# A change to a kernel

A Trainium2 kernel in raw Bass. Each change is traced through the code before it is run; then its result is given, and at the end why.

## The inputs

The reference program's inputs, by name, type and shape:

~~~text
x: float32 [6250, 256]
src: int32 [200000]
dst: int32 [200000]
L0_gnn_W: float32 [256, 256]
L0_gnn_b: float32 [256]
L0_mix_ln1_g: float32 [256]
L0_mix_ln1_b: float32 [256]
L0_mix_Wx: float32 [256, 256]
L0_mix_bx: float32 [256]
L0_mix_Wq: float32 [32, 4]
L0_mix_Wk: float32 [32, 4]
L0_mix_Wv: float32 [32, 32]
L0_mix_Wo: float32 [256, 256]
L0_mix_bo: float32 [256]
L0_mix_ln2_g: float32 [256]
L0_mix_ln2_b: float32 [256]
L0_mix_W1: float32 [256, 1024]
L0_mix_b1: float32 [1024]
L0_mix_W2: float32 [1024, 256]
L0_mix_b2: float32 [256]
L0_ffn_Wg: float32 [256, 8]
L0_ffn_bg: float32 [8]
L0_ffn_W1: float32 [8, 256, 1024]
L0_ffn_b1: float32 [8, 1024]
L0_ffn_W2: float32 [8, 1024, 256]
L0_ffn_b2: float32 [8, 256]
~~~

## The kernel

This version passes the check below. Parts that the changes do not touch are left out, as marked.

~~~python
from contextlib import ExitStack
import numpy as np
import concourse.bass as bass
from concourse import mybir
F32 = mybir.dt.float32
I32 = mybir.dt.int32
U32 = mybir.dt.uint32
BF16 = mybir.dt.bfloat16
ALU = mybir.AluOpType
ACT = mybir.ActivationFunctionType
X = mybir.AxisListType.X
P = 128
K = 4
R = 8
BATCH = 7
TM = 256
EPS = 1e-5
NO_NODE = 1 << 20
APART = 1 << 21
RSQRT_SEED = 0x5F3759DF
def tiles_of(n_nodes):
    tiles = -(-n_nodes // P)
    return -(-tiles // BATCH) * BATCH
def groups_of(n_edges):
    groups = -(-n_edges // (P * K))
    return -(-groups // R) * R
def row(t, i):
    return t[:, bass.ds(i, 1), :].rearrange("p o c -> p (o c)")
def col(t, i):
    return t[:, bass.ds(i, 1)]
def slot_free(b, i):
    return b * BATCH + (i + 1 if i or BATCH % 2 == 0 else 2)
class Steps:
    def __init__(self, engine, semaphore):
        self.engine, self.semaphore, self.n = engine, semaphore, 0
    def __call__(self, instruction):
        self.n += 1
        instruction.then_inc(self.semaphore, 1)
        self.engine.wait_ge(self.semaphore, self.n)
    def restart(self):
        self.engine.sem_clear(self.semaphore)
        self.n = 0
def build(nc, n_nodes, x, edges, dst_line, dst_next, gnn_W, gnn_b, ln1_g, ln1_b, Wx, bx, Wq, Wk, Wv, Wo, bo,
          ln2_g, ln2_b, W1, b1, W2, b2, Wg, bg, EW1, Eb1, EW2, Eb2, out):
    T = x.shape[0] // P
    NP = T * P
    C = x.shape[1]
    CC = C // P
    NG = edges.shape[0]
    F = W1.shape[1]
    FC = F // P
    DH, KR = Wq.shape
    H = C // DH
    QK = H * KR
    NX = EW1.shape[0]
    CAP = NP + TM
    MT = (2 * NP + NX * (TM - 1)) // TM
    MT += MT % 2
    HALVES = TM // P
    NI = -(-NP // TM)
    GP = NG // R
    NB = T // BATCH
    LAST = n_nodes - (T - 1) * P
    PAD_TILES = [t for t in range(T) if n_nodes - t * P < P]
    table = nc.dram_tensor("xn_table", [NP, C], F32, kind="Internal").ap()
    regions = nc.dram_tensor("expert_rows", [NX * CAP + TM, C + 1], F32, kind="Internal").ap()
    answers = nc.dram_tensor("expert_answers", [2 * NP, C], F32, kind="Internal").ap()
    ctx = ExitStack()
    with ctx:
        def sb(name, shape, dt=F32, scope=ctx):
            return scope.enter_context(nc.sbuf_tensor(name, shape, dt))
        def sem(name):
            return ctx.enter_context(nc.semaphore(name))
# ... lines 74 to 77 left out
        ident = sb("ident", [P, P])
        ones_b = sb("ones_b", [P, P], BF16)
        eb1 = sb("eb1", [P, NX * FC])
        route_i = sb("route_i", [P, 2 * MT + NX], I32)
        late = ExitStack()
        ew1 = sb("ew1", [P, 2, CC, F], scope=late)
        ew2 = sb("ew2", [P, 2, FC, C], scope=late)
        eb1_t = sb("eb1_t", [P, 2, FC], scope=late)
        eb2_t = sb("eb2_t", [P, 2, C], scope=late)
        xrow = sb("xrow", [P, 2, HALVES, C + 1], scope=late)
        xcol = sb("xcol", [P, CC, TM], scope=late)
        hid = sb("hid", [P, FC, TM], scope=late)
        ans = sb("ans", [P, 2, HALVES, C], scope=late)
        home = sb("home", [P, 2, HALVES], I32, scope=late)
        back = sb("back", [P, 2, 2, BATCH, C], scope=late)
        late.close()
        early = ExitStack()
# ... lines 95 to 97 left out
        below = sb("below", [R, T, GP], scope=scan)
        nbelow = sb("nbelow", [R, T], scope=scan)
        first_i = sb("first_i", [R, GP], I32, scope=scan)
        first = sb("first", [R, GP], scope=scan)
        scan.close()
        G = sb("G", [P, R, K, C + 1], scope=early)
# ... lines 104 to 117 left out
        lane = sb("lane", [P, P], scope=early)
# ... lines 119 to 121 left out
        before = sb("before", [P, P], BF16, scope=early)
        padneg = sb("padneg", [P, 1], scope=early)
        region8 = sb("region8", [P, NX + 1], scope=early)
        wrong = sb("wrong", [P, 1], scope=early)
        fsum = sb("fsum", [P, 1], scope=early)
        ones_f = sb("ones_f", [P, P], scope=early)
        bounds = sb("bounds", [P, T + 3], I32, scope=early)
        mlane = sb("mlane", [P, MT], scope=early)
        nlane = sb("nlane", [P, NI], scope=early)
        filler = sb("filler", [P, C + 1], scope=early)
        setup = ExitStack()
# ... lines 133 to 155 left out
        zrow = sb("zrow", [P, C + 1], BF16, scope=setup)
        iot = sb("iot", [P, P], I32, scope=setup)
        tok_i = sb("tok_i", [P, T], I32, scope=setup)
        mlane_i = sb("mlane_i", [P, MT], I32, scope=setup)
        pcol_i = sb("pcol_i", [P, 2], I32, scope=setup)
        stats7 = sb("stats7", [P, BATCH, 6], scope=setup)
        mvb = sb("mvb", [P, BATCH, 2], scope=setup)
# ... lines 163 to 170 left out
        tiles = ExitStack()
# ... lines 172 to 196 left out
        rs1 = sb("rs1", [P, 1], scope=tiles)
        cnt = sb("cnt", [P, 4, NX], scope=tiles)
        many = sb("many", [P, NX, NI], scope=tiles)
        base9 = sb("base9", [P, NX + 1], scope=tiles)
        done = sb("done", [P, MT, NX + 1], scope=tiles)
        mrow = sb("mrow", [P, 3, MT], scope=tiles)
        tiles.close()
        early.close()
        bank = [ctx.enter_context(nc.psum_tensor(f"bank{i}", [P, 512], F32)) for i in range(8)]
        names = """weights_loaded blocks_loaded edges_scanned heads_zeroed pool_ready
# ... lines 207 to 215 left out
            z3_done z3_transposed z3T_copied gates_done picks_done ranks_done places_done scattered
            scatters_begun gathers_begun answers_begun
            y_done taken_done picks_counted tables_done filled
            rows_transposed rows_copied expert_y answer_done weights_done
            out_done out_stored""".split()
        S = {n: sem(n) for n in names}
        x_in = [sem(f"x_in{b}") for b in range(NB)]
        edge_in = [sem(f"edge_in{r}") for r in range(R)]
        gathered = [sem(f"gathered{r}") for r in range(R)]
        hidden = [sem(f"hidden{i}") for i in range(FC // 2)]
        gelued = [sem(f"gelued{i}") for i in range(FC // 2)]
        expert_in = [sem(f"expert_in{j}") for j in range(2)]
        expert_out = [sem(f"expert_out{j}") for j in range(2)]
        back_in = [sem(f"back_in{b}") for b in range(2)]
        N_WEIGHTS = 17
        block = ctx.enter_context(nc.Block())
        @block.sync
        def _(sp):
# ... lines 234 to 239 left out
            sp.dma_start(first_i[:], edges[:, 0:1, K:K + 1].rearrange("(r g) a b -> r (g a b)", r=R),
                         allow_slow_non_contiguous=True).then_inc(S["edges_scanned"], 16)
            for tile, src in ((wx, Wx), (wo, Wo), (gw, gnn_W), (w1, W1), (w2, W2), (wg, Wg)):
                sp.dma_start(tile[:], src.rearrange("(c p) n -> p c n", p=P)).then_inc(S["weights_loaded"], 16)
# ... lines 244 to 251 left out
            sp.dma_start(eb1[:].rearrange("p (e c) -> p e c", e=NX), Eb1.rearrange("e (c p) -> p e c", p=P),
                         allow_slow_non_contiguous=True).then_inc(S["weights_loaded"], 16)
            sp.wait_ge(S["heads_zeroed"], 1)
            for h in range(H):
# ... lines 256 to 260 left out
                sp.dma_start(table[b * BATCH * P:(b + 1) * BATCH * P, :].rearrange("(t p) c -> p t c", p=P),
                             xn[:, b * BATCH:(b + 1) * BATCH, :]).then_inc(S["table_stored"], 16)
            sp.wait_ge(S["bounds_done"], 1)
            laps = sp.value_load(bounds[0:1, T + 2:T + 3], min_val=1, max_val=T)
            with sp.Fori(0, laps) as lap:
                with sp.Fori(0, NG // R) as b:
                    for r in range(R):
                        sp.wait_ge(S["groups_free"], lap * NG + b * R + (r + 1))
                        sp.dma_start(edge[:, r, :], edges[bass.ds(b * R + r, 1), :, :]
                                     .rearrange("o p k -> (o p) k")).then_inc(edge_in[r], 16)
            def load_expert(i, j):
                expert = sp.value_load(route_i[0:1, bass.ds(i, 1)], min_val=0, max_val=NX - 1)
                start = sp.value_load(route_i[0:1, bass.ds(i + MT, 1)], min_val=0, max_val=NX * CAP)
                sp.dma_start(xrow[:, j, :, :], regions[bass.ds(start, TM), :]
                             .rearrange("(h p) c -> p h c", p=P)).then_inc(expert_in[j], 16)
                sp.dma_start(ew1[:, j, :, :], EW1[bass.ds(expert, 1), :, :]
                             .rearrange("o (c p) f -> p (o c) f", p=P)).then_inc(expert_in[j], 16)
                sp.dma_start(ew2[:, j, :, :], EW2[bass.ds(expert, 1), :, :]
                             .rearrange("o (c p) f -> p (o c) f", p=P)).then_inc(expert_in[j], 16)
                sp.dma_start(eb1_t[:, j, :], eb1[:, bass.ds(expert * FC, FC)]).then_inc(expert_in[j], 16)
                sp.dma_start(eb2_t[:, j, :], Eb2[bass.ds(expert, 1), :].rearrange("o c -> (o c)")
                             .partition_broadcast(P)).then_inc(expert_in[j], 16)
            sp.wait_ge(S["tables_done"], 1)
            for e in range(NX):
                start = sp.value_load(route_i[0:1, 2 * MT + e:2 * MT + e + 1], min_val=0, max_val=NX * CAP)
                for h in range(HALVES):
                    sp.dma_start(regions[bass.ds(start + h * P, P), :], filler[:]).then_inc(S["filled"], 16)
            for h in range(HALVES):
                sp.dma_start(regions[NX * CAP + h * P:NX * CAP + (h + 1) * P, :], filler[:]).then_inc(S["filled"], 16)
            sp.wait_ge(S["filled"], 16 * HALVES * (NX + 1))
            sp.wait_ge(S["scattered"], 32 * T)
            for j in range(2):
                load_expert(j, j)
            with sp.Fori(1, MT // 2) as pair:
                for j in range(2):
                    sp.wait_ge(S["answer_done"], pair * 2 + j)
                    load_expert(pair * 2 + j, j)
            for j in range(2):
                sp.wait_ge(expert_out[j], 16 * HALVES * (MT // 2))
            for b in range(NB):
                if b >= 2:
                    sp.wait_ge(S["out_done"], 2 * BATCH * (b - 1))
# ... lines 303 to 307 left out
        def _(pool):
            nc.gpsimd.iota(iot[:], pattern=[[1, P]], base=0, channel_multiplier=0)
            nc.gpsimd.iota(pcol_i[:, 0:1], pattern=[[0, 1]], base=0, channel_multiplier=1)
            nc.gpsimd.iota(tok_i[:], pattern=[[P, T]], base=0, channel_multiplier=1)
            nc.gpsimd.iota(mlane_i[:], pattern=[[1, MT]], base=0, channel_multiplier=0)
            nc.gpsimd.iota(hmask_i[:], pattern=[[1, H], [0, DH]], base=0, channel_multiplier=0)
            nc.gpsimd.memset(heads[:], 0.0).then_inc(S["heads_zeroed"], 1)
            nc.gpsimd.memset(taken[:], 0.0)
            nc.gpsimd.memset(zero[:], 0.0)
# ... lines 317 to 320 left out
            nc.gpsimd.memset(filler[:, 0:C], 0.0)
            nc.gpsimd.memset(filler[:, C:C + 1], float(2 * NP)).then_inc(S["pool_ready"], 1)
            def scatter(s):
                pool.wait_ge(S["places_done"], s + 1)
                pool.sem_inc(S["scatters_begun"], 1)
                for k in range(2):
                    pool.indirect_dma_start(out=regions[:, :],
                                            out_offset=bass.IndirectOffsetOnAxis(ap=place_i[:, k:k + 1], axis=0),
                                            in_=sent[:, k, :], in_offset=None).then_inc(S["scattered"], 16)
            pool.wait_ge(S["bounds_done"], 1)
            nc.gpsimd.memset(G[:, :, :, C:C + 1], 1.0).then_inc(S["ring_has_ones"], 1)
            laps = pool.value_load(bounds[0:1, T + 2:T + 3], min_val=1, max_val=T)
            next_tile = pool.alloc_register("next_tile")
            its_end = pool.alloc_register("its_end")
            pool.reg_mov(next_tile, 0)
            pool.reg_load(its_end, bounds[0:1, 2:3])
            pool.wait_ge(S["table_stored"], 16 * NB)
            def fill_ring(b, blocks, first):
                for r in range(R):
                    pool.wait_ge(edge_in[r], blocks * 16)
                    pool.sem_inc(S["gathers_begun"], 1)
                    for k in range(K):
                        pool.indirect_dma_start(
                            out=G[:, r, k, 0:C], out_offset=None, in_=table[:, :],
                            in_offset=bass.IndirectOffsetOnAxis(ap=edge[:, r, k:k + 1], axis=0)
                        ).then_inc(gathered[r], 16)
                    if r > 0:
                        pool.wait_ge(gathered[r - 1], blocks * (16 * K))
                    elif not first:
                        pool.wait_ge(gathered[R - 1], b * (16 * K))
                    pool.sem_inc(S["groups_ready"], 1)
                with pool.While(lambda: pool.snap(its_end) < blocks * R - 1):
                    scatter(pool.snap(next_tile, min_val=0, max_val=T - 1))
                    pool.reg_add(next_tile, next_tile, 1)
                    pool.reg_load(its_end, bounds[0:1, bass.ds(pool.snap(next_tile, min_val=0, max_val=T - 1) + 2, 1)])
            fill_ring(0, 1, True)
            with pool.Fori(1, laps * (NG // R)) as b:
                fill_ring(b, pool.snap(b + 1), False)
            pool.wait_ge(gathered[R - 1], laps * (NG // R) * (16 * K))
            pool.sem_inc(S["groups_ready"], 1)
            with pool.Fori(pool.snap(next_tile, min_val=0, max_val=T - 1), T) as s:
                scatter(s)
            with pool.Fori(0, MT // 2) as pair:
                for j in range(2):
                    pool.wait_ge(S["answer_done"], pair * 2 + (j + 2))
                    pool.sem_inc(S["answers_begun"], 1)
                    for h in range(HALVES):
                        pool.indirect_dma_start(out=answers[:, :],
                                                out_offset=bass.IndirectOffsetOnAxis(ap=home[:, j, h:h + 1], axis=0),
                                                in_=ans[:, j, h, :], in_offset=None,
                                                bounds_check=2 * NP - 1, oob_is_err=False
                                                ).then_inc(expert_out[j], 16)
        @block.vector
        def _(dve):
            v = nc.vector
# ... lines 376 to 393 left out
            def bc(ap, shape):
                return ap.to_broadcast(shape)
# ... lines 396 to 427 left out
            step(v.tensor_copy(rep[:, 0, :, :], bc(lncol[:, 1, :].unsqueeze(2), [P, CC, P])))
            v.tensor_copy(rep[:, 1, :, :], bc(lncol[:, 4, :].unsqueeze(2), [P, CC, P])).then_inc(S["columns_repeated"], 1)
            dve.wait_ge(S["bounds_counted"], 1)
            step(v.tensor_scalar(gl[:, 0, :], bank[0][:, 0:T], -1.0, 0.0, ALU.add, ALU.max))
# ... lines 432 to 435 left out
            step(v.scalar_tensor_tensor(gl[:, 0, :], gl[:, 1, :], fsum[:], gl[:, 0, :], ALU.mult, ALU.add))
            step(v.tensor_copy(bounds[:, 1:T + 1], gl[:, 0, :]))
            step(v.memset(bounds[:, 0:1], 0))
            step(v.memset(bounds[:, T + 1:T + 2], 1 << 30))
            step(v.tensor_scalar(wrong[:], fsum[:], float(APART), None, ALU.mult))
            step(v.tensor_scalar(tbase[:, 1, :], tbase[:, 0, :], wrong[:], None, ALU.add))
            step(v.tensor_copy(tbase[:, 1, 0:1], tbase[:, 0, 0:1]))
            v.tensor_scalar(bounds[:, T + 2:T + 3], fsum[:], float(T - 1), 1.0, ALU.mult, ALU.add
                            ).then_inc(S["bounds_done"], 1)
            dve.wait_ge(S["wx_transposed"], 1)
            for i in range(CC):
# ... lines 447 to 518 left out
            def visit(t, u, nodes):
                dve.wait_ge(S["groups_ready"], u + 2)
                for pair in range(K // 2):
                    dve.wait_ge(S["onehot_used"], (u + t) * 2 + (pair + 1))
                    for k in (2 * pair, 2 * pair + 1):
                        ins = v.tensor_scalar(onehot[:, k, :], nodes, row(edge, u % R)[:, K + k:K + k + 1], None,
                                              ALU.is_equal)
                    ins.then_inc(S["onehot_done"], 1)
# ... lines 527 to 577 left out
            def finish(t, tp1):
                dve.wait_ge(S["y_done"], tp1)
                step(v.tensor_tensor(row(acc, t), bank[4][:, 0:C], part[:], ALU.add))
            def tile(t, tp1, earlier):
                step.restart()
                attention(t, tp1)
                edges_of(t)
                mean(t)
                if earlier != "none":
                    if earlier == "some":
                        dve.wait_ge(S["scattered"], (t - 1) * 32)
                    route(dve.snap(t - 1) if earlier == "some" else 0, t)
                finish(t, tp1)
            dve.wait_ge(S["attend_copied"], 1)
            tile(0, 1, "none")
            tile(1, 2, "first")
            with dve.Fori(2, T) as t:
                tile(t, dve.snap(t + 1), "some")
            step.restart()
            dve.wait_ge(S["scattered"], (T - 1) * 32)
            route(T - 1, T)
            dve.wait_ge(S["picks_counted"], 1)
# ... lines 600 to 603 left out
            step(v.tensor_reduce(n_tiles, many[:], X, ALU.add))
            step(v.tensor_tensor_scan(ends, ones_f[:, 0:NX], n_tiles, 0.0, ALU.mult, ALU.add))
            step(v.tensor_tensor(starts, ends, n_tiles, ALU.subtract))
            step(v.tensor_copy(base9[:], region8[:]))
            step(v.scalar_tensor_tensor(base9[:, 0:NX], starts, -float(TM), region8[:, 0:NX], ALU.mult, ALU.add))
            step(v.tensor_tensor(done[:, :, 0:NX], bc(ends.unsqueeze(1), [P, MT, NX]),
                                 bc(mlane[:].unsqueeze(2), [P, MT, NX]), ALU.is_le))
            expert, alive, start = (mrow[:, i, :] for i in range(3))
            step(v.tensor_reduce(expert, done[:, :, 0:NX], X, ALU.add))
            step(v.tensor_tensor(done[:], bc(lane[:, 0:NX + 1].unsqueeze(1), [P, MT, NX + 1]),
                                 bc(expert.unsqueeze(2), [P, MT, NX + 1]), ALU.is_equal))
            step(v.tensor_tensor(done[:], done[:], bc(base9[:].unsqueeze(1), [P, MT, NX + 1]), ALU.mult))
            step(v.tensor_reduce(start, done[:], X, ALU.add))
            step(v.tensor_scalar(alive, expert, float(NX), float(TM), ALU.is_lt, ALU.mult))
            step(v.tensor_tensor(alive, alive, mlane[:], ALU.mult))
            step(v.tensor_tensor(start, start, alive, ALU.add))
            step(v.tensor_scalar(expert, expert, float(NX - 1), None, ALU.min))
            step(v.tensor_copy(route_i[:, 0:MT], expert))
            step(v.tensor_copy(route_i[:, MT:2 * MT], start))
            v.tensor_tensor(route_i[:, 2 * MT:], region8[:, 0:NX], count, ALU.add).then_inc(S["tables_done"], 1)
            dve.sem_inc(S["answer_done"], 1)
            def add_bias(pair, pairs, first):
                for j in range(2):
                    dve.wait_ge(expert_in[j], pairs * 80)
                    if not first:
                        dve.wait_ge(expert_out[j], pair * (16 * HALVES))
                    v.tensor_copy(home[:, j, :], xrow[:, j, :, C])
                    dve.wait_ge(S["expert_y"], pair * 2 + (j + 1))
                    for h in range(HALVES):
                        ins = v.tensor_tensor(ans[:, j, h, :], bank[4 + h][:, 0:C], eb2_t[:, j, :], ALU.add)
                    ins.then_inc(S["answer_done"], 1)
            add_bias(0, 1, True)
            with dve.Fori(1, MT // 2) as pair:
                add_bias(pair, dve.snap(pair + 1), False)
            dve.wait_ge(S["weights_done"], 1)
            step.restart()
            step(v.tensor_scalar(wgt[:, 0, :], wgt[:, 1, :], 1.0, None, ALU.add))
# ... lines 641 to 652 left out
        def _(act):
# ... lines 654 to 667 left out
            def tile(t, tp1, routed):
                act.wait_ge(S["q_transposed"], tp1)
                a.activation(qT[0:QK, :], bank[1][0:QK, C:C + P], ACT.Copy).then_inc(S["qT_copied"], 1)
                act.wait_ge(S["z2_transposed"], tp1)
                a.activation(z2T[:].rearrange("p c q -> p (c q)"), bank[1][:, 0:C], ACT.Copy).then_inc(S["z2T_copied"], 1)
                for fc in range(FC):
                    if fc == 0:
                        act.wait_ge(S["hidden_a"], tp1)
                    if fc == FC // 2:
                        act.wait_ge(S["hidden_b"], tp1)
                    ins = a.activation(hT[:, fc, :], bank[5 + fc // 4][:, fc % 4 * P:(fc % 4 + 1) * P], ACT.Gelu,
                                       bias=b1f[:, fc:fc + 1])
                    if fc == FC // 2 - 1:
                        ins.then_inc(S["gelu_a"], 1)
                ins.then_inc(S["gelu_b"], 1)
                if routed:
                    gate(t)
                act.wait_ge(S["agg_transposed"], tp1)
                a.activation(aggT[:].rearrange("p c q -> p (c q)"), bank[7][:, 0:C], ACT.Copy).then_inc(S["aggT_copied"], 1)
            def gate(n):
                act.wait_ge(S["z3_transposed"], n)
                a.activation(z3T[:].rearrange("p c q -> p (c q)"), bank[3][:, 0:C], ACT.Copy).then_inc(S["z3T_copied"], 1)
            act.wait_ge(S["attend_copied"], 1)
            tile(0, 1, False)
            with act.Fori(1, T) as t:
                tile(t, act.snap(t + 1), True)
            gate(T)
            act.wait_ge(S["tables_done"], 1)
            a.activation(wgt[:, 1, :], gap[:], ACT.Exp).then_inc(S["weights_done"], 1)
            def copy_rows(n):
                act.wait_ge(S["rows_transposed"], n)
                a.activation(xcol[:].rearrange("p c q -> p (c q)"), bank[6][:], ACT.Copy).then_inc(S["rows_copied"], 1)
            def gelus(j, n):
                for fc in range(FC):
                    if fc % 2 == 0:
                        act.wait_ge(hidden[fc // 2], n)
                    ins = a.activation(hid[:, fc, :], bank[fc // 2][:, fc % 2 * TM:(fc % 2 + 1) * TM], ACT.Gelu,
                                       bias=eb1_t[:, j, fc:fc + 1])
                    if fc % 2:
                        ins.then_inc(gelued[fc // 2], 1)
            copy_rows(1)
            with act.Fori(0, MT // 2 - 1) as pair:
                for j in range(2):
                    n = act.snap(pair * 2 + (j + 1))
                    gelus(j, n)
                    copy_rows(n + 1)
            gelus(0, MT - 1)
            copy_rows(MT)
            gelus(1, MT)
            for b in range(NB):
                act.wait_ge(S["out_done"], 2 * BATCH * (b + 1))
                act.dma_start(out[b * BATCH * P:(b + 1) * BATCH * P, :].rearrange("(t p) c -> p t c", p=P),
                              acc[:, b * BATCH:(b + 1) * BATCH, :]).then_inc(S["out_stored"], 16)
            act.wait_ge(S["out_stored"], 16 * NB)
        @block.tensor
        def _(pe):
            mm, tr = nc.tensor.matmul, nc.tensor.transpose
            W = 2 * QK + C
            pe.wait_ge(S["columns_repeated"], 1)
            mm(bank[0][:, 0:T], ones_f[0:R, :], nbelow[:], start=True, stop=True)
            mm(bank[1][:, 0:1], ones_f[:], wrong[:], start=True, stop=True).then_inc(S["bounds_counted"], 1)
            for i in range(CC):
                for c in range(CC):
# ... lines 731 to 794 left out
            ins.then_inc(S["attend_done"], 1)
            pe.wait_ge(S["attend_copied"], 1)
            pe.wait_ge(S["ring_has_ones"], 1)
            pe.sem_inc(S["groups_free"], R)
            pe.sem_inc(S["onehot_used"], K // 2)
            def visit(t, u, first):
                for k in range(K):
                    if k % 2 == 0:
                        pe.wait_ge(S["onehot_done"], (u + t) * 2 + (k // 2 + 1))
                    ins = mm(bank[0][:, 0:C + 1], onehot[:, k, :],
                             G[:, bass.ds(u % R, 1), k, :].rearrange("p o c -> p (o c)"),
                             start=(first and k == 0), stop=False, skip_group_check=True)
                    if k == 0 and not first:
                        ins.then_inc(S["groups_free"], 1)
                    if k % 2:
                        ins.then_inc(S["onehot_used"], 1)
            def gate(n):
                pe.wait_ge(S["z3_done"], n)
                for c in range(CC):
                    ins = tr(bank[3][:, c * P:(c + 1) * P], sent[:, 0, c * P:(c + 1) * P], ident[:])
                ins.then_inc(S["z3_transposed"], 1)
            def gate_logits(n):
                pe.wait_ge(S["z3T_copied"], n)
                for c in range(CC):
                    ins = mm(bank[3][:, C:C + NX], z3T[:, c, :], wg[:, c, :], start=(c == 0), stop=(c == CC - 1))
                ins.then_inc(S["gates_done"], 1)
            def ranks(n):
                pe.wait_ge(S["picks_done"], n)
                mm(bank[3][:, C + NX:C + 2 * NX], before[:], both[:], start=True, stop=False)
                mm(bank[3][:, C + NX:C + 2 * NX], ones_b[:], taken[:], start=False, stop=True
                   ).then_inc(S["ranks_done"], 1)
# ... lines 826 to 873 left out
            ranks(T)
            pe.wait_ge(S["places_done"], T)
            mm(bank[0][:, 0:NX], ones_b[:], taken[:], start=True, stop=True).then_inc(S["picks_counted"], 1)
            def rows_of(j, n):
                pe.wait_ge(expert_in[j], n)
                for c in range(CC):
                    for h in range(HALVES):
                        ins = tr(bank[6][:, c * TM + h * P:c * TM + (h + 1) * P], xrow[:, j, h, c * P:(c + 1) * P],
                                 ident[:])
                ins.then_inc(S["rows_transposed"], 1)
            def up(j, n):
                pe.wait_ge(S["rows_copied"], n)
                for fc in range(FC):
                    for c in range(CC):
                        ins = mm(bank[fc // 2][:, fc % 2 * TM:(fc % 2 + 1) * TM],
                                 ew1[:, j, c, fc * P:(fc + 1) * P], xcol[:, c, :], start=(c == 0), stop=(c == CC - 1))
                    if fc % 2:
                        ins.then_inc(hidden[fc // 2], 1)
            def down(j, n):
                pe.wait_ge(S["answer_done"], n)
                for fc in range(FC):
                    if fc % 2 == 0:
                        pe.wait_ge(gelued[fc // 2], n)
                    for h in range(HALVES):
                        ins = mm(bank[4 + h][:, 0:C], hid[:, fc, h * P:(h + 1) * P], ew2[:, j, fc, :],
                                 start=(fc == 0), stop=(fc == FC - 1))
                ins.then_inc(S["expert_y"], 1)
            rows_of(0, 80)
            with pe.Fori(0, MT // 2 - 1) as pair:
                for j in range(2):
                    n = pe.snap(pair * 2 + (j + 1))
                    up(j, n)
                    rows_of(1 - j, (pair + (1 + j)) * 80)
                    down(j, n)
            up(0, MT - 1)
            rows_of(1, MT // 2 * 80)
            down(0, MT - 1)
            up(1, MT)
            down(1, MT)
def kernel(**inputs):
    import concourse.bacc as _bacc
    from concourse.bass_utils import run_bass_kernel_spmd as _run
    a = {n: np.ascontiguousarray(v) for n, v in inputs.items()}
    n_nodes, width = a["x"].shape
    n_edges = a["src"].shape[0]
    rows, groups = tiles_of(n_nodes) * P, groups_of(n_edges)
    x = np.zeros((rows, width), np.float32)
    x[:n_nodes] = a["x"]
    src = np.zeros(groups * P * K, np.int32)
    src[:n_edges] = a["src"]
    dst = np.full(groups * P * K + 1, NO_NODE, np.int32)
    dst[:n_edges] = a["dst"]
    edges = np.concatenate([src.reshape(groups, P, K), dst[:-1].reshape(groups, P, K)], axis=2)
    given = {"x": x, "edges": np.ascontiguousarray(edges), "dst_line": dst[:-1].copy(), "dst_next": dst[1:].copy()}
    for n in ("gnn_W", "gnn_b", "mix_ln1_g", "mix_ln1_b", "mix_Wx", "mix_bx", "mix_Wq", "mix_Wk", "mix_Wv",
              "mix_Wo", "mix_bo", "mix_ln2_g", "mix_ln2_b", "mix_W1", "mix_b1", "mix_W2", "mix_b2",
              "ffn_Wg", "ffn_bg", "ffn_W1", "ffn_b1", "ffn_W2", "ffn_b2"):
        given[n] = a["L0_" + n]
    nc = _bacc.Bacc("TRN2", target_bir_lowering=False, num_devices=1)
    aps = [nc.dram_tensor(f"in_{n}", v.shape, mybir.dt.from_np(v.dtype), kind="ExternalInput").ap()
           for n, v in given.items()]
    out = nc.dram_tensor("out", (rows, width), F32, kind="ExternalOutput").ap()
    build(nc, n_nodes, *aps, out)
    r = _run(nc, [{f"in_{n}": v for n, v in given.items()}], core_ids=[0])
    return r.results[0]["out"][:n_nodes]
~~~

## The check

Each version is built for the chip and then run in the instruction-level simulator with its race detector on. The run must end, and the outputs must be finite and agree with the reference within bounds. A version can fail by a data race, a semaphore race, a deadlock, NaN or inf, wrong values, a read of memory that it has not written, or a refusal by the build. The simulator fills memory that was never written with NaN and refuses most reads of bytes that still belong to an earlier tile. The race detector takes semaphore waits and drains, with what follows from them, as order. Queue order serves between TensorE's matmuls and transposes, except in the row-tile case below; on another engine it does not order a compute instruction's write after an earlier compute instruction's read, whatever the distance. It also counts as data races, when nothing orders them, two engines on one PSUM bank and 32-partition quadrant, reads included; two matmuls from different row tiles of one tiling mode into one bank and quadrant; and two Pool instructions in which different Q7 cores both read or both write the same 16 partitions, the cores being counted from each operand's start partition. A wait on an engine's compute instruction covers its earlier compute instructions. Most reads of SBUF or PSUM bytes last written under another tensor's name are refused, padding included.

## Change 1, to the kernel above

~~~diff
--- before.py
+++ after.py
@@ -54,8 +54,6 @@
     QK = H * KR
     NX = EW1.shape[0]
     CAP = NP + TM
-    MT = (2 * NP + NX * (TM - 1)) // TM
-    MT += MT % 2
     HALVES = TM // P
     NI = -(-NP // TM)
     GP = NG // R
@@ -78,17 +76,17 @@
         ident = sb("ident", [P, P])
         ones_b = sb("ones_b", [P, P], BF16)
         eb1 = sb("eb1", [P, NX * FC])
-        route_i = sb("route_i", [P, 2 * MT + NX], I32)
+        route_i = sb("route_i", [P, 3 * NX + 1], I32)
         late = ExitStack()
         ew1 = sb("ew1", [P, 2, CC, F], scope=late)
         ew2 = sb("ew2", [P, 2, FC, C], scope=late)
         eb1_t = sb("eb1_t", [P, 2, FC], scope=late)
         eb2_t = sb("eb2_t", [P, 2, C], scope=late)
-        xrow = sb("xrow", [P, 2, HALVES, C + 1], scope=late)
+        xrow = sb("xrow", [P, HALVES, C + 1], scope=late)
         xcol = sb("xcol", [P, CC, TM], scope=late)
         hid = sb("hid", [P, FC, TM], scope=late)
-        ans = sb("ans", [P, 2, HALVES, C], scope=late)
-        home = sb("home", [P, 2, HALVES], I32, scope=late)
+        ans = sb("ans", [P, HALVES, C], scope=late)
+        home = sb("home", [P, 3, HALVES], I32, scope=late)
         back = sb("back", [P, 2, 2, BATCH, C], scope=late)
         late.close()
         early = ExitStack()
@@ -125,8 +123,8 @@
         wrong = sb("wrong", [P, 1], scope=early)
         fsum = sb("fsum", [P, 1], scope=early)
         ones_f = sb("ones_f", [P, P], scope=early)
-        bounds = sb("bounds", [P, T + 3], I32, scope=early)
-        mlane = sb("mlane", [P, MT], scope=early)
+        bounds = sb("bounds", [P, T + 4], I32, scope=early)
+        mlane = sb("mlane", [P, T], scope=early)
         nlane = sb("nlane", [P, NI], scope=early)
         filler = sb("filler", [P, C + 1], scope=early)
         setup = ExitStack()
@@ -156,7 +154,7 @@
         zrow = sb("zrow", [P, C + 1], BF16, scope=setup)
         iot = sb("iot", [P, P], I32, scope=setup)
         tok_i = sb("tok_i", [P, T], I32, scope=setup)
-        mlane_i = sb("mlane_i", [P, MT], I32, scope=setup)
+        mlane_i = sb("mlane_i", [P, T], I32, scope=setup)
         pcol_i = sb("pcol_i", [P, 2], I32, scope=setup)
         stats7 = sb("stats7", [P, BATCH, 6], scope=setup)
         mvb = sb("mvb", [P, BATCH, 2], scope=setup)
@@ -197,9 +195,6 @@
         rs1 = sb("rs1", [P, 1], scope=tiles)
         cnt = sb("cnt", [P, 4, NX], scope=tiles)
         many = sb("many", [P, NX, NI], scope=tiles)
-        base9 = sb("base9", [P, NX + 1], scope=tiles)
-        done = sb("done", [P, MT, NX + 1], scope=tiles)
-        mrow = sb("mrow", [P, 3, MT], scope=tiles)
         tiles.close()
         early.close()
         bank = [ctx.enter_context(nc.psum_tensor(f"bank{i}", [P, 512], F32)) for i in range(8)]
@@ -216,7 +211,7 @@
             z3_done z3_transposed z3T_copied gates_done picks_done ranks_done places_done scattered
             scatters_begun gathers_begun answers_begun
             y_done taken_done picks_counted tables_done filled
-            rows_transposed rows_copied expert_y answer_done weights_done
+            rows_in rows_transposed rows_copied home_taken answers_out answers_free expert_y answer_done weights_done
             out_done out_stored""".split()
         S = {n: sem(n) for n in names}
         x_in = [sem(f"x_in{b}") for b in range(NB)]
@@ -225,8 +220,12 @@
         hidden = [sem(f"hidden{i}") for i in range(FC // 2)]
         gelued = [sem(f"gelued{i}") for i in range(FC // 2)]
         expert_in = [sem(f"expert_in{j}") for j in range(2)]
-        expert_out = [sem(f"expert_out{j}") for j in range(2)]
         back_in = [sem(f"back_in{b}") for b in range(2)]
+        def tiles_of_expert(engine, half, j):
+            return (engine.value_load(route_i[0:1, bass.ds(half * 2 + j, 1)], min_val=0, max_val=NP // TM + 1),
+                    engine.value_load(route_i[0:1, bass.ds(half * 2 + (NX + j), 1)], min_val=0, max_val=4 * NP // TM))
+        def all_tiles(engine):
+            return engine.value_load(route_i[0:1, 2 * NX:2 * NX + 1], min_val=0, max_val=4 * NP // TM)
         N_WEIGHTS = 17
         block = ctx.enter_context(nc.Block())
         @block.sync
@@ -261,18 +260,14 @@
                 sp.dma_start(table[b * BATCH * P:(b + 1) * BATCH * P, :].rearrange("(t p) c -> p t c", p=P),
                              xn[:, b * BATCH:(b + 1) * BATCH, :]).then_inc(S["table_stored"], 16)
             sp.wait_ge(S["bounds_done"], 1)
-            laps = sp.value_load(bounds[0:1, T + 2:T + 3], min_val=1, max_val=T)
+            laps = sp.value_load(bounds[0:1, T + 3:T + 4], min_val=1, max_val=T)
             with sp.Fori(0, laps) as lap:
                 with sp.Fori(0, NG // R) as b:
                     for r in range(R):
                         sp.wait_ge(S["groups_free"], lap * NG + b * R + (r + 1))
                         sp.dma_start(edge[:, r, :], edges[bass.ds(b * R + r, 1), :, :]
                                      .rearrange("o p k -> (o p) k")).then_inc(edge_in[r], 16)
-            def load_expert(i, j):
-                expert = sp.value_load(route_i[0:1, bass.ds(i, 1)], min_val=0, max_val=NX - 1)
-                start = sp.value_load(route_i[0:1, bass.ds(i + MT, 1)], min_val=0, max_val=NX * CAP)
-                sp.dma_start(xrow[:, j, :, :], regions[bass.ds(start, TM), :]
-                             .rearrange("(h p) c -> p h c", p=P)).then_inc(expert_in[j], 16)
+            def load_expert(expert, j):
                 sp.dma_start(ew1[:, j, :, :], EW1[bass.ds(expert, 1), :, :]
                              .rearrange("o (c p) f -> p (o c) f", p=P)).then_inc(expert_in[j], 16)
                 sp.dma_start(ew2[:, j, :, :], EW2[bass.ds(expert, 1), :, :]
@@ -280,23 +275,39 @@
                 sp.dma_start(eb1_t[:, j, :], eb1[:, bass.ds(expert * FC, FC)]).then_inc(expert_in[j], 16)
                 sp.dma_start(eb2_t[:, j, :], Eb2[bass.ds(expert, 1), :].rearrange("o c -> (o c)")
                              .partition_broadcast(P)).then_inc(expert_in[j], 16)
+            def load_rows(start, g):
+                sp.wait_ge(S["rows_transposed"], g + 1)
+                sp.wait_ge(S["home_taken"], g + 1)
+                sp.dma_start(xrow[:], regions[bass.ds(start, TM), :].rearrange("(h p) c -> p h c", p=P)
+                             ).then_inc(S["rows_in"], 16)
             sp.wait_ge(S["tables_done"], 1)
+            load_expert(0, 0)
             for e in range(NX):
-                start = sp.value_load(route_i[0:1, 2 * MT + e:2 * MT + e + 1], min_val=0, max_val=NX * CAP)
+                start = sp.value_load(route_i[0:1, 2 * NX + 1 + e:2 * NX + 2 + e], min_val=0, max_val=NX * CAP)
                 for h in range(HALVES):
                     sp.dma_start(regions[bass.ds(start + h * P, P), :], filler[:]).then_inc(S["filled"], 16)
             for h in range(HALVES):
                 sp.dma_start(regions[NX * CAP + h * P:NX * CAP + (h + 1) * P, :], filler[:]).then_inc(S["filled"], 16)
             sp.wait_ge(S["filled"], 16 * HALVES * (NX + 1))
             sp.wait_ge(S["scattered"], 32 * T)
-            for j in range(2):
-                load_expert(j, j)
-            with sp.Fori(1, MT // 2) as pair:
+            with sp.Fori(0, NX // 2) as half:
                 for j in range(2):
-                    sp.wait_ge(S["answer_done"], pair * 2 + j)
-                    load_expert(pair * 2 + j, j)
-            for j in range(2):
-                sp.wait_ge(expert_out[j], 16 * HALVES * (MT // 2))
+                    e = sp.snap(half * 2 + j)
+                    n, before_it = tiles_of_expert(sp, half, j)
+                    with sp.If(n > 0):
+                        load_rows(e * CAP, before_it)
+                    if j == 0:
+                        sp.wait_ge(S["answer_done"], before_it + 1)
+                        load_expert(e + 1, 1)
+                    else:
+                        with sp.If(half < NX // 2 - 1):
+                            sp.wait_ge(S["answer_done"], before_it + 1)
+                            load_expert(nc.s_assert_within(e + 1, 0, NX - 1), 0)
+                    with sp.If(n > 1):
+                        with sp.Fori(1, n) as i:
+                            load_rows(sp.snap(e * CAP + i * TM, min_val=0, max_val=NX * CAP), before_it + i)
+            load_rows(NX * CAP, all_tiles(sp))
+            sp.wait_ge(S["answers_free"], all_tiles(sp) + 1)
             for b in range(NB):
                 if b >= 2:
                     sp.wait_ge(S["out_done"], 2 * BATCH * (b - 1))
@@ -309,7 +320,7 @@
             nc.gpsimd.iota(iot[:], pattern=[[1, P]], base=0, channel_multiplier=0)
             nc.gpsimd.iota(pcol_i[:, 0:1], pattern=[[0, 1]], base=0, channel_multiplier=1)
             nc.gpsimd.iota(tok_i[:], pattern=[[P, T]], base=0, channel_multiplier=1)
-            nc.gpsimd.iota(mlane_i[:], pattern=[[1, MT]], base=0, channel_multiplier=0)
+            nc.gpsimd.iota(mlane_i[:], pattern=[[1, T]], base=0, channel_multiplier=0)
             nc.gpsimd.iota(hmask_i[:], pattern=[[1, H], [0, DH]], base=0, channel_multiplier=0)
             nc.gpsimd.memset(heads[:], 0.0).then_inc(S["heads_zeroed"], 1)
             nc.gpsimd.memset(taken[:], 0.0)
@@ -329,11 +340,11 @@
                                             in_=sent[:, k, :], in_offset=None).then_inc(S["scattered"], 16)
             pool.wait_ge(S["bounds_done"], 1)
             nc.gpsimd.memset(G[:, :, :, C:C + 1], 1.0).then_inc(S["ring_has_ones"], 1)
-            laps = pool.value_load(bounds[0:1, T + 2:T + 3], min_val=1, max_val=T)
+            laps = pool.value_load(bounds[0:1, T + 3:T + 4], min_val=1, max_val=T)
             next_tile = pool.alloc_register("next_tile")
             its_end = pool.alloc_register("its_end")
             pool.reg_mov(next_tile, 0)
-            pool.reg_load(its_end, bounds[0:1, 2:3])
+            pool.reg_load(its_end, bounds[0:1, 3:4])
             pool.wait_ge(S["table_stored"], 16 * NB)
             def fill_ring(b, blocks, first):
                 for r in range(R):
@@ -349,10 +360,12 @@
                     elif not first:
                         pool.wait_ge(gathered[R - 1], b * (16 * K))
                     pool.sem_inc(S["groups_ready"], 1)
-                with pool.While(lambda: pool.snap(its_end) < blocks * R - 1):
-                    scatter(pool.snap(next_tile, min_val=0, max_val=T - 1))
-                    pool.reg_add(next_tile, next_tile, 1)
-                    pool.reg_load(its_end, bounds[0:1, bass.ds(pool.snap(next_tile, min_val=0, max_val=T - 1) + 2, 1)])
+                    if r % (R // 2) == R // 2 - 1:
+                        with pool.While(lambda: pool.snap(its_end) < b * R + r):
+                            scatter(pool.snap(next_tile, min_val=0, max_val=T - 1))
+                            pool.reg_add(next_tile, next_tile, 1)
+                            pool.reg_load(its_end, bounds[0:1, bass.ds(
+                                pool.snap(next_tile, min_val=0, max_val=T - 1) + 3, 1)])
             fill_ring(0, 1, True)
             with pool.Fori(1, laps * (NG // R)) as b:
                 fill_ring(b, pool.snap(b + 1), False)
@@ -360,16 +373,18 @@
             pool.sem_inc(S["groups_ready"], 1)
             with pool.Fori(pool.snap(next_tile, min_val=0, max_val=T - 1), T) as s:
                 scatter(s)
-            with pool.Fori(0, MT // 2) as pair:
-                for j in range(2):
-                    pool.wait_ge(S["answer_done"], pair * 2 + (j + 2))
-                    pool.sem_inc(S["answers_begun"], 1)
-                    for h in range(HALVES):
-                        pool.indirect_dma_start(out=answers[:, :],
-                                                out_offset=bass.IndirectOffsetOnAxis(ap=home[:, j, h:h + 1], axis=0),
-                                                in_=ans[:, j, h, :], in_offset=None,
-                                                bounds_check=2 * NP - 1, oob_is_err=False
-                                                ).then_inc(expert_out[j], 16)
+            pool.wait_ge(S["tables_done"], 1)
+            pool.sem_inc(S["answers_free"], 1)
+            with pool.Fori(0, all_tiles(pool)) as g:
+                pool.wait_ge(S["answer_done"], g + 2)
+                pool.sem_inc(S["answers_begun"], 1)
+                for h in range(HALVES):
+                    pool.indirect_dma_start(out=answers[:, :],
+                                            out_offset=bass.IndirectOffsetOnAxis(ap=home[:, 0, h:h + 1], axis=0),
+                                            in_=ans[:, h, :], in_offset=None,
+                                            bounds_check=2 * NP - 1, oob_is_err=False).then_inc(S["answers_out"], 16)
+                pool.wait_ge(S["answers_out"], (g + 1) * (16 * HALVES))
+                pool.sem_inc(S["answers_free"], 1)
         @block.vector
         def _(dve):
             v = nc.vector
@@ -436,11 +451,11 @@
             step(v.scalar_tensor_tensor(gl[:, 0, :], gl[:, 1, :], fsum[:], gl[:, 0, :], ALU.mult, ALU.add))
             step(v.tensor_copy(bounds[:, 1:T + 1], gl[:, 0, :]))
             step(v.memset(bounds[:, 0:1], 0))
-            step(v.memset(bounds[:, T + 1:T + 2], 1 << 30))
+            step(v.memset(bounds[:, T + 1:T + 3], 1 << 30))
             step(v.tensor_scalar(wrong[:], fsum[:], float(APART), None, ALU.mult))
             step(v.tensor_scalar(tbase[:, 1, :], tbase[:, 0, :], wrong[:], None, ALU.add))
             step(v.tensor_copy(tbase[:, 1, 0:1], tbase[:, 0, 0:1]))
-            v.tensor_scalar(bounds[:, T + 2:T + 3], fsum[:], float(T - 1), 1.0, ALU.mult, ALU.add
+            v.tensor_scalar(bounds[:, T + 3:T + 4], fsum[:], float(T - 1), 1.0, ALU.mult, ALU.add
                             ).then_inc(S["bounds_done"], 1)
             dve.wait_ge(S["wx_transposed"], 1)
             for i in range(CC):
@@ -604,37 +619,32 @@
             step(v.tensor_reduce(n_tiles, many[:], X, ALU.add))
             step(v.tensor_tensor_scan(ends, ones_f[:, 0:NX], n_tiles, 0.0, ALU.mult, ALU.add))
             step(v.tensor_tensor(starts, ends, n_tiles, ALU.subtract))
-            step(v.tensor_copy(base9[:], region8[:]))
-            step(v.scalar_tensor_tensor(base9[:, 0:NX], starts, -float(TM), region8[:, 0:NX], ALU.mult, ALU.add))
-            step(v.tensor_tensor(done[:, :, 0:NX], bc(ends.unsqueeze(1), [P, MT, NX]),
-                                 bc(mlane[:].unsqueeze(2), [P, MT, NX]), ALU.is_le))
-            expert, alive, start = (mrow[:, i, :] for i in range(3))
-            step(v.tensor_reduce(expert, done[:, :, 0:NX], X, ALU.add))
-            step(v.tensor_tensor(done[:], bc(lane[:, 0:NX + 1].unsqueeze(1), [P, MT, NX + 1]),
-                                 bc(expert.unsqueeze(2), [P, MT, NX + 1]), ALU.is_equal))
-            step(v.tensor_tensor(done[:], done[:], bc(base9[:].unsqueeze(1), [P, MT, NX + 1]), ALU.mult))
-            step(v.tensor_reduce(start, done[:], X, ALU.add))
-            step(v.tensor_scalar(alive, expert, float(NX), float(TM), ALU.is_lt, ALU.mult))
-            step(v.tensor_tensor(alive, alive, mlane[:], ALU.mult))
-            step(v.tensor_tensor(start, start, alive, ALU.add))
-            step(v.tensor_scalar(expert, expert, float(NX - 1), None, ALU.min))
-            step(v.tensor_copy(route_i[:, 0:MT], expert))
-            step(v.tensor_copy(route_i[:, MT:2 * MT], start))
-            v.tensor_tensor(route_i[:, 2 * MT:], region8[:, 0:NX], count, ALU.add).then_inc(S["tables_done"], 1)
+            step(v.tensor_copy(route_i[:, 0:NX], n_tiles))
+            step(v.tensor_copy(route_i[:, NX:2 * NX], starts))
+            step(v.tensor_copy(route_i[:, 2 * NX:2 * NX + 1], ends[:, NX - 1:NX]))
+            v.tensor_tensor(route_i[:, 2 * NX + 1:], region8[:, 0:NX], count, ALU.add).then_inc(S["tables_done"], 1)
             dve.sem_inc(S["answer_done"], 1)
-            def add_bias(pair, pairs, first):
+            dve.sem_inc(S["home_taken"], 1)
+            dve.wait_ge(S["tables_done"], 1)
+            dve.wait_ge(S["rows_in"], 16)
+            v.tensor_copy(home[:, 1, :], xrow[:, :, C]).then_inc(S["home_taken"], 1)
+            with dve.Fori(0, NX // 2) as half:
                 for j in range(2):
-                    dve.wait_ge(expert_in[j], pairs * 80)
-                    if not first:
-                        dve.wait_ge(expert_out[j], pair * (16 * HALVES))
-                    v.tensor_copy(home[:, j, :], xrow[:, j, :, C])
-                    dve.wait_ge(S["expert_y"], pair * 2 + (j + 1))
-                    for h in range(HALVES):
-                        ins = v.tensor_tensor(ans[:, j, h, :], bank[4 + h][:, 0:C], eb2_t[:, j, :], ALU.add)
-                    ins.then_inc(S["answer_done"], 1)
-            add_bias(0, 1, True)
-            with dve.Fori(1, MT // 2) as pair:
-                add_bias(pair, dve.snap(pair + 1), False)
+                    n, before_it = tiles_of_expert(dve, half, j)
+                    with dve.If(n > 0):
+                        with dve.Fori(0, n) as i:
+                            g = dve.snap(before_it + i)
+                            step.restart()
+                            dve.wait_ge(S["rows_in"], (g + 2) * 16)
+                            v.tensor_copy(home[:, 2, :], xrow[:, :, C]).then_inc(S["home_taken"], 1)
+                            dve.wait_ge(S["home_taken"], g + 3)
+                            dve.wait_ge(S["answers_free"], g + 1)
+                            step(v.tensor_copy(home[:, 0, :], home[:, 1, :]))
+                            step(v.tensor_copy(home[:, 1, :], home[:, 2, :]))
+                            dve.wait_ge(S["expert_y"], g + 1)
+                            for h in range(HALVES):
+                                ins = v.tensor_tensor(ans[:, h, :], bank[4 + h][:, 0:C], eb2_t[:, j, :], ALU.add)
+                            ins.then_inc(S["answer_done"], 1)
             dve.wait_ge(S["weights_done"], 1)
             step.restart()
             step(v.tensor_scalar(wgt[:, 0, :], wgt[:, 1, :], 1.0, None, ALU.add))
@@ -695,7 +705,7 @@
             act.wait_ge(S["tables_done"], 1)
             a.activation(wgt[:, 1, :], gap[:], ACT.Exp).then_inc(S["weights_done"], 1)
             def copy_rows(n):
-                act.wait_ge(S["rows_transposed"], n)
+                act.wait_ge(S["rows_transposed"], n + 1)
                 a.activation(xcol[:].rearrange("p c q -> p (c q)"), bank[6][:], ACT.Copy).then_inc(S["rows_copied"], 1)
             def gelus(j, n):
                 for fc in range(FC):
@@ -706,14 +716,14 @@
                     if fc % 2:
                         ins.then_inc(gelued[fc // 2], 1)
             copy_rows(1)
-            with act.Fori(0, MT // 2 - 1) as pair:
+            with act.Fori(0, NX // 2) as half:
                 for j in range(2):
-                    n = act.snap(pair * 2 + (j + 1))
-                    gelus(j, n)
-                    copy_rows(n + 1)
-            gelus(0, MT - 1)
-            copy_rows(MT)
-            gelus(1, MT)
+                    n, before_it = tiles_of_expert(act, half, j)
+                    with act.If(n > 0):
+                        with act.Fori(0, n) as i:
+                            g = act.snap(before_it + i)
+                            gelus(j, g + 1)
+                            copy_rows(g + 2)
             for b in range(NB):
                 act.wait_ge(S["out_done"], 2 * BATCH * (b + 1))
                 act.dma_start(out[b * BATCH * P:(b + 1) * BATCH * P, :].rearrange("(t p) c -> p t c", p=P),
@@ -723,6 +733,7 @@
         def _(pe):
             mm, tr = nc.tensor.matmul, nc.tensor.transpose
             W = 2 * QK + C
+            pe.sem_inc(S["groups_free"], R)
             pe.wait_ge(S["columns_repeated"], 1)
             mm(bank[0][:, 0:T], ones_f[0:R, :], nbelow[:], start=True, stop=True)
             mm(bank[1][:, 0:1], ones_f[:], wrong[:], start=True, stop=True).then_inc(S["bounds_counted"], 1)
@@ -795,7 +806,6 @@
             ins.then_inc(S["attend_done"], 1)
             pe.wait_ge(S["attend_copied"], 1)
             pe.wait_ge(S["ring_has_ones"], 1)
-            pe.sem_inc(S["groups_free"], R)
             pe.sem_inc(S["onehot_used"], K // 2)
             def visit(t, u, first):
                 for k in range(K):
@@ -874,11 +884,11 @@
             ranks(T)
             pe.wait_ge(S["places_done"], T)
             mm(bank[0][:, 0:NX], ones_b[:], taken[:], start=True, stop=True).then_inc(S["picks_counted"], 1)
-            def rows_of(j, n):
-                pe.wait_ge(expert_in[j], n)
+            def rows_of(n):
+                pe.wait_ge(S["rows_in"], n * 16)
                 for c in range(CC):
                     for h in range(HALVES):
-                        ins = tr(bank[6][:, c * TM + h * P:c * TM + (h + 1) * P], xrow[:, j, h, c * P:(c + 1) * P],
+                        ins = tr(bank[6][:, c * TM + h * P:c * TM + (h + 1) * P], xrow[:, h, c * P:(c + 1) * P],
                                  ident[:])
                 ins.then_inc(S["rows_transposed"], 1)
             def up(j, n):
@@ -898,18 +908,19 @@
                         ins = mm(bank[4 + h][:, 0:C], hid[:, fc, h * P:(h + 1) * P], ew2[:, j, fc, :],
                                  start=(fc == 0), stop=(fc == FC - 1))
                 ins.then_inc(S["expert_y"], 1)
-            rows_of(0, 80)
-            with pe.Fori(0, MT // 2 - 1) as pair:
+            pe.sem_inc(S["rows_transposed"], 1)
+            pe.wait_ge(S["tables_done"], 1)
+            rows_of(1)
+            with pe.Fori(0, NX // 2) as half:
                 for j in range(2):
-                    n = pe.snap(pair * 2 + (j + 1))
-                    up(j, n)
-                    rows_of(1 - j, (pair + (1 + j)) * 80)
-                    down(j, n)
-            up(0, MT - 1)
-            rows_of(1, MT // 2 * 80)
-            down(0, MT - 1)
-            up(1, MT)
-            down(1, MT)
+                    n, before_it = tiles_of_expert(pe, half, j)
+                    pe.wait_ge(expert_in[j], (half + 1) * 64)
+                    with pe.If(n > 0):
+                        with pe.Fori(0, n) as i:
+                            g = pe.snap(before_it + i)
+                            up(j, g + 1)
+                            rows_of(g + 2)
+                            down(j, g + 1)
 def kernel(**inputs):
     import concourse.bacc as _bacc
     from concourse.bass_utils import run_bass_kernel_spmd as _run
~~~

### Trace

1. The hunks, in order.
- `MT` is removed.
- `route_i` becomes `[P, 3*NX+1]`; `xrow` and `ans` lose their two slots; `home` gets three slots.
- `bounds` becomes `T+4` wide; `mlane` and `mlane_i` become `T` wide.
- `base9`, `done`, `mrow` are removed.
- New semaphores `rows_in`, `home_taken`, `answers_out`, `answers_free`; `expert_out` is removed; helpers `tiles_of_expert`, `all_tiles`.
- SP: `laps` from `T+3`; `load_expert` has four DMAs; new `load_rows`; per-expert loop.
- Pool: iota width; `its_end` from column `next_tile+3`; `While` moved inside the `r` loop; new answer loop.
- DVE: sentinels at `T+1:T+3`; route tables; the `home` shift.
- ACT: `copy_rows` waits `n+1`; per-expert loop.
- PE: `groups_free` seed moved to the top; `rows_of` on `rows_in`; per-expert loop.

2. Tables. Columns are `0:NX` counts, `NX:2NX` starts, `2NX` total G, then NX fill starts: width `3NX+1`, all written before `tables_done`. SP, Pool, ACT and PE wait on `tables_done`, and DVE waits on its own increment before loading. `bounds` columns 0, `1..T`, `T+1..T+2` and `T+3` are all written before `bounds_done`. By its declared bound, the largest read for `its_end` is `(T-1)+3 = T+2`, a sentinel. The writers of `mlane` and `nlane` are left out.

3. Early `groups_free`. Is `edge` now loaded over live setup memory? SP's edge DMAs still follow `sp.wait_ge(S["bounds_done"], 1)` and the table stores. The old seed came after `attend_copied`. The declaration of `edge` falls in lines left out (104 to 117, among the `early` tiles that precede `setup`), so its placement is not printed. The `scan` scope closes before `G`, and its tiles `nbelow`, `first` may alias that area. `nbelow` is read by the matmul before `bounds_counted`, which DVE waits on before `bounds_done`, so scan use ends before the loads. Gathers into `G` follow `bounds_done` too.

4. `load_expert(0, 0)` now follows only `tables_done`. `ew1`, `ew2`, `eb1_t`, `eb2_t` are in `late`, which is closed before `early` opens, so they reuse the first `early` bytes (`scan`, then `G` and its neighbours). Before, the load waited for `filled` and `scattered >= 32*T`. Which early tiles are still live after `tables_done`? `filler` (read by fill DMAs), and `sent`, `place_i` (read by the last scatter). Slot 0 of `ew1` and `ew2` lies at the start. With C=256 (bank 6 holds `CC*TM` = 512) and FC=8 (hidden in banks 0 to 3), F=1024: `ew1` is 16 KiB, `ew2` 16 KiB, and `eb2_t` ends at 32768+64+2048 = 34880 bytes. `G` is 8·4·257·4 = 32896 bytes. So `eb1_t` and `eb2_t` slot 0 (bytes 32768 to about 33856) touch the end of `G` and the tiles declared just after it, lines left out. `filler` comes after `lane`, `ones_f` and 14 unprinted lines. `G` readers (PE visits) precede `picks_counted`, hence `tables_done`. Gather completion reaches DVE through `groups_ready`. If `sent` sat directly after `G` it would race with the last scatter; that placement is not printed.

5. Rows pipeline. Seeds: `rows_transposed` 1, `home_taken` 1, `answer_done` 1, `answers_free` 1. `load_rows(g)` waits both counters at `g+1`. g=0 passes on the seeds. g=1 needs transposes of tile 0 and the copy into `home[:,1]`. In trip g, DVE copies rows g+1 and raises `home_taken` to g+3; PE's `rows_of(g+2)` raises `rows_transposed` to g+3; load g+2 waits for g+3 on both. Only one DMA is ever in flight on `rows_in`, so each multiple of 16 names one load. The last trip g=G-1 needs `(G+1)*16`, supplied by `load_rows(NX*CAP, G)` of filler rows.

6. Expert weights. Four DMAs give 64 per load; PE waits `(half+1)*64`. Overwriting slot 1-j with expert e+1 waits `answer_done >= before_it+1`, meaning all tiles of expert e-1 are answered, which covers PE, ACT (`gelued` to `expert_y`) and DVE reads. ACT's read of `eb1_t` follows `hidden`, DVE's read of `eb2_t` follows `expert_y`, both after PE's wait. An empty expert would allow two loads into one slot unordered; this depends on data. Deadlock test: SP loads the first rows of e before waiting on `answer_done`; the answer of tile `before_it-1` needs `rows_in` for tile `before_it`, just issued. If n=0 that load is skipped and the wait would block for ever, but only when an expert gets no token among 2·NP picks, which is unlikely.

7. PSUM bank 6. PE's first `rows_of(1)`, then `up(j,1)` waits `rows_copied >= 1`, so `rows_of(2)` follows ACT's read. `copy_rows(g+2)` waits `rows_transposed >= g+3`, issued after `up(g+1)` on PE, which covers the `xcol` reads. `hid` overwrite waits `hidden` of the next `up`, queued after `down`. Banks 4 and 5 are guarded by `answer_done >= g+1`.

8. `home` on DVE. Trip 0: `home_taken >= 3` covers both copies, since it needs the seed and two increments. The `step` copies are waited on. The write to `home[:,2]` in trip g+1 follows the waited read. The write to `home[:,0]` and `ans` follows `answers_free >= g+1`, which Pool raises after `answers_out` reaches `g*32`. Pool's scatter waits `answer_done >= g+2`, covering the shift. SP's final wait `G+1` follows the last scatter. `step.restart()` inside the loop clears after every earlier step increment was waited on; at the first trip the last step was `route_i[:, 2NX]`, also waited.

9. Pool `While`. Tile s is now scattered once `bounds[s+3] < b*R+r`, two tiles of lag, tested twice per block. Scatter s needs route(s), run in `tile(s+1)`, whose edges end before those of tile s+2; so `places_done` is reachable. But `tile(s+2)` on DVE waits `scattered >= (s+1)*32` after `edges_of(s+2)`, meaning scatter s. Pool issues it only when its position p passes `bounds[s+3]`, the last group of tile s+2 (columns hold tile t at t+1). Can Pool get there? It needs `edge_in` up to p, at most `bounds[s+3]+4`, which needs `groups_free >= p+1`. With the seed of 8 and PE having freed groups before u = `bounds[s+3]`, the count is about u+8, enough for u+5. `edges_of(s+2)` needs `groups_ready >= u+2`, raised at position u+1, before any blocking scatter of later tiles. At the end the tail loop scatters the rest after the final increment. No cycle appears.

10. The tail loop covers the tiles that the `While` leaves, giving `32*T` in all.

11. Weighing. No certain fault appears in printed lines. The riskiest new access is the early `load_expert(0, 0)` over `early` memory, closed for `G` by `sp.wait_ge(S["tables_done"], 1)`, open only for unprinted neighbours. Next come an empty expert (deadlock) and build limits on nested dynamic loops. The forecast is a pass, with a data race from step 4 the likeliest alternative.

Verdict before the run: it passes the check (chance of passing: 57 in 100).

### Result

The version deadlocked.

~~~text
DeadlockException: Deadlock detected!
simulate(): machine quiescent with 15 timeline(s) still parked — deadlock:
  Core 0: SP waits for DVE, DVE waits for SP.
  The program has branches, so an instruction said to be still to come may never run.
  Core 0: SP is stuck at I-4388 (FusedRegOps, just before kernel.py:271): answer_done (Sem180) is 6 and must be >= 7. DVE I-2773 (TensorTensor, kernel.py:646) adds 1 on each pass of its loop, and DVE is stuck in that loop at I-2823; 1 more instruction would add to it.
  Core 0: DVE is stuck at I-2823 (TensorCopy, kernel.py:639): rows_in (Sem173) is 96 and must be >= 112. SP I-450 (DMACopy, kernel.py:281) adds 16 on each pass of its loop, and SP is stuck in that loop at I-4388; 4 more instructions would add to it.
  Core 0: ACT is stuck at I-3582 (Activation, kernel.
~~~

## Trying a fix

Step 6 found this deadlock and called its condition unlikely. SP's answer wait for 7 means `before_it` is 6. `rows_in` is 96, six loads, so `n` was 0 and `load_rows` was skipped. DVE needs 112 to answer tile 5. A minimum of one tile per expert cures both branches.

~~~diff
--- before.py
+++ after.py
@@ -618,4 +618,5 @@
                                  ALU.is_gt))
             step(v.tensor_reduce(n_tiles, many[:], X, ALU.add))
+            step(v.tensor_scalar(n_tiles, n_tiles, 1.0, None, ALU.max))
             step(v.tensor_tensor_scan(ends, ones_f[:, 0:NX], n_tiles, 0.0, ALU.mult, ALU.add))
             step(v.tensor_tensor(starts, ends, n_tiles, ALU.subtract))
~~~

Every expert now loads rows before its answer wait, and its tile also separates successive loads into one weight slot. An empty region starts with `TM` filler rows, whose home `2 * NP` the bounds check drops. Counts and starts share the raised values; the total stays at most `2 * NP / TM + NX - 1`, near the declared bound for a small `T`. A fault hidden in the closing part remains possible, but a pass is likely. Chance of passing: 80 in 100.

The patched version passed the check.

The run confirms that giving every expert at least one tile ends the deadlock and passes the check. The patched version was not run on a chip. The patch cures the fault rather than quieting the check: `load_rows` now always comes before the answer wait. It gives up skipping empty experts, each of which costs one tile of filler rows. The forecast's claim about where an empty region's filler starts likely holds, but it rests on left-out lines that set `region8`.

## Why change 1 failed

The rule comes from the waits: a wait for tile g's answer may block SP's queue only once SP has issued the rows of tile g+1, because DVE takes those rows before it answers tile g.

Before the change, the list of `MT` tiles had no branch on an expert's count, and each load after the first two waited only for the answer of the tile two places back.

The cycle lies in the program's own waits, so a chip given the same routing would hang too (not run).

The trace in hindsight. Step 6 found the cycle and discarded it: "only when an expert gets no token among 2·NP picks, which is unlikely." The spread of picks over experts was assumed; nothing printed gives it. The code itself treats an empty expert as a live case, with `min_val=0` on the count and `If(n > 0)` on SP, DVE, ACT and PE. Step 11 then ranked a hang on a permitted input below a race resting on unprinted placement.

Step 6's block needs an earlier tile and a wait after the skipped load. An empty expert before the first tile passes on the seed of `answer_done`, and an empty last expert has no such wait.

The byte sums of step 4 and the counts of steps 5 and 9 recount correctly. Step 4's count of unprinted lines before `filler` leaves out lines 119 to 121: there are 17 after `G`, not 14, which changes nothing in its argument.

The race feared in step 4 did not appear: the patched version keeps `load_expert(0, 0)` directly after `tables_done` and passed with the race detector on. Step 6's two unordered loads into one slot were possible where the first two experts are empty. In the patched version each expert has a tile, and its answer follows PE's wait on `expert_in[j]`, so the next load into that slot is ordered.

To carry over. Where a producer's step is put under a data-dependent `If(n > 0)` and a wait that does not depend on `n > 0` follows on the same queue, run the n = 0 trip by hand against any consumer that looks ahead. A cycle found there counts as a fault unless something rules n = 0 out; that it seems unlikely does not.
